# A change to a kernel

A Trainium2 kernel in raw Bass. Each change is traced through the code before it is run; then its result is given, and at the end why.

## The inputs

From the reference program:

~~~python
kernel_name = 'mk_seq_preln_d2_jaxref_r4_d866c9'
~~~

The reference program's inputs, by name, type and shape:

~~~text
L0_attn_x: float32 [16, 512, 256]
L0_attn_w_qkv: float32 [256, 768]
L0_attn_b_qkv: float32 [768]
L0_attn_w_out: float32 [256, 256]
L0_attn_b_out: float32 [256]
L0_ffn_U1: float32 [256, 64]
L0_ffn_V1: float32 [64, 1024]
L0_ffn_b1: float32 [1024]
L0_ffn_U2: float32 [1024, 64]
L0_ffn_V2: float32 [64, 256]
L0_ffn_b2: float32 [256]
L1_attn_Wqkv: float32 [16, 48]
L1_attn_bqkv: float32 [48]
L1_attn_Wr: float32 [256, 256]
L1_attn_br: float32 [256]
L1_ffn_w_up: float32 [1024, 256]
L1_ffn_w_down: float32 [256, 1024]
~~~

## The kernel

This version passes the check below. Parts that the changes do not touch are left out, as marked.

~~~python
from contextlib import ExitStack
import numpy as np
import concourse.bass as bass
from concourse import mybir
F32 = mybir.dt.float32
BF16 = mybir.dt.bfloat16
ALU = mybir.AluOpType
ACT = mybir.ActivationFunctionType
AX_X = mybir.AxisListType.X
P = 128
Q_PARTS = (0, 0, 1, 0, 2, 1)
K_PARTS = (0, 1, 0, 2, 0, 1)
# ... lines 13 to 18 left out
B_COLS = 640 + 8 * 128
# ... lines 20 to 36 left out
        for part in range(3):
# ... lines 38 to 42 left out
    def wait_ge(self, sem, value):
        name = sem.name
        if value > self.passed.get(name, 0):
            self.e.wait_ge(sem, value)
            self.passed[name] = value
def semaphores(nc, ctx, stage, names):
    return {n: ctx.enter_context(nc.semaphore(f"{stage}_{n}")) for n in names.split()}
class Net:
    def __init__(self, nc, ctx, B, L, D):
        self.nc, self.B, self.L, self.D = nc, B, L, D
        self.T = L // P
        sb = lambda n, s, d=F32: ctx.enter_context(nc.sbuf_tensor(n, s, d))
# ... lines 55 to 63 left out
        self.banks = [ctx.enter_context(nc.psum_tensor(f"bank{i}", [P, 512], F32)) for i in range(8)]
# ... lines 65 to 94 left out
    for pair in range(2):
# ... lines 96 to 101 left out
UNITS = units_of_group()
N_UNITS = len(UNITS)
# ... lines 104 to 106 left out
ATTEND = ((3,), (2,), (1, 0))
BACK_LAG = 10
TURN_SLOT = 3
S_BUFS, INV_BUFS, PROB_BUFS = 11, 3, 13
# ... lines 111 to 117 left out
def attended_by(n):
    g, u = divmod(n, N_UNITS)
    part = max(k for k, blocks in enumerate(ATTEND) for _, ib, _ in UNITS[u] if ib in blocks)
# ... lines 121 to 146 left out
        half, at = divmod(n, HALF_UNITS)
# ... lines 148 to 155 left out
class AttentionWeights:
    def __init__(self, net, ctx, kind, args):
        self.net, self.kind, self.args = net, kind, args
        sb = lambda n, s: ctx.enter_context(net.nc.sbuf_tensor(f"{kind}_{n}", s, F32))
        D = net.D
# ... lines 161 to 171 left out
    def load(self, q):
        a, D = self.args, self.net.D
# ... lines 174 to 190 left out
def load_start(net, ctx, x_dram, cf_dram, cb_dram, weights):
    nc = net.nc
    net.x_loaded = [ctx.enter_context(nc.semaphore(f"x{b}_loaded")) for b in range(net.B)]
    s = semaphores(nc, ctx, "start", "const_b const_f")
    with nc.sbuf_tensor("stage_b", [P, B_COLS], F32) as stage, nc.Block() as block:
# ... lines 196 to 223 left out
    g, at = divmod(n - RATIO_GROUP, N_UNITS)
    return g if at == 0 and 0 <= g < groups else None
def ratio_row_at(n, rows):
    for step, at in enumerate(RATIO_ROW):
# ... lines 228 to 243 left out
def ratio_attention(net, w):
    nc, B, L, D, T = net.nc, net.B, net.L, net.D, net.T
    halves, total = 2 * B, 2 * B * HALF_UNITS
    post = ratio_post_uses(total)
    with ExitStack() as ctx:
        s = semaphores(nc, ctx, "ratio", RATIO_SEMS)
        sb = lambda n, sh, d=F32: ctx.enter_context(nc.sbuf_tensor(f"ratio_{n}", sh, d))
        qs = sb("q_stack", [P, 2, HALF, L], BF16)
        ks = sb("k_stack", [P, 2, HALF, L], BF16)
        xnT = sb("xn_T", [P, 2, L])
        xn = sb("xn", [P, 2, D])
# ... lines 255 to 268 left out
        sq = sb("squares", [P, 2, L])
# ... lines 270 to 276 left out
        den_bank, dot_banks, exp_banks, o_bank, prep_bank, post_bank = bk[0], bk[1:3], bk[3:5], bk[5], bk[6], bk[7]
        sides = "qk"
        gathered = lambda half: (s[f"gathered{half % 2}"], 16 * 14 * (half // 2 + 1))
        def pe(q):
            e = q.e
            def turn_x(b, pair):
                use = ratio_prep(b, f"x{pair}")
                q.wait_ge(s["xn"], 2 * b + pair + 1)
                q.wait_ge(s["prep_read"], use - 1)
                turn_blocks(e, prep_bank, lambda t: xn[:, t % 2, :], pair, net.ident).then_inc(s["prep_filled"])
# ... lines 287 to 349 left out
            def turn_row(b, pair):
                q.wait_ge(s["post_read"], post["turned", b, pair] - 1)
# ... lines 352 to 372 left out
            for n in range(total + 2 * HALF_UNITS):
# ... lines 374 to 390 left out
                g, part = divmod(n - BACK_LAG - N_UNITS, N_UNITS)
                if 0 <= g < total // N_UNITS and part < len(ATTEND):
# ... lines 393 to 395 left out
                    attend(e, g, part, o_bank, values_ones, prob).then_inc(s["attended"])
        def act(q):
            e = q.e
            def inverse_root(n):
                wd = width(UNITS[n % N_UNITS])
                to = inv[:, n % INV_BUFS, 0:wd]
                q.wait_ge(s["denoms"], n + 1)
                q.wait_ge(s["ratio"], n - INV_BUFS + 1)
                e.activation(to, den_bank[:, 0:wd], ACT.Ln, scale=-2.0, bias=net.eps_ratio[:, :]).then_inc(s["log_den"])
                q.wait_ge(s["log_den"], n + 1)
                e.activation(to, to, ACT.Exp, scale=-0.5).then_inc(s["inv_root"])
# ... lines 407 to 412 left out
            def root(b):
# ... lines 414 to 417 left out
                e.activation(net.rstd[:, cols], net.rstd[:, cols], ACT.Exp, scale=-0.5).then_inc(s["rstd"])
            def keep_x(b, pair):
                q.wait_ge(s["prep_filled"], ratio_prep(b, f"x{pair}"))
                e.activation(xnT[:, :, pair * 256:(pair + 1) * 256],
                             prep_bank[:, :].rearrange("p (c t) -> p c t", c=2), ACT.Copy).then_inc(s["prep_read"])
            def split(half, side):
# ... lines 424 to 428 left out
                e.activation(parts[:, side, 0, :], prep_bank[:, :], ACT.Identity, bias=bias).then_inc(s["hi"])
                q.wait_ge(s["prep_filled"], ratio_prep(b - 1, f"n{m}") if b else 0)
                e.activation(sq[:, side, :], prep_bank[:, :], ACT.Square, bias=bias).then_inc(s["squares"])
            def norm(half):
# ... lines 433 to 436 left out
                e.activation(n_parts[:, 0, :], prep_bank[0:64, :], ACT.Copy).then_inc(s["norm_hi"])
            def keep_row(b, pair):
                q.wait_ge(s["post_filled"], post["turned", b, pair])
                e.activation(oT[:, :, :], post_bank[:, :].rearrange("p (c t) -> p c t", c=2), ACT.Copy).then_inc(s["post_read"])
# ... lines 441 to 465 left out
        def dve(q):
            e = q.e
            def normal(b, pair):
                q.wait_ge(net.x_loaded[b], 16)
                q.wait_ge(s["rstd"], b + 1)
                q.wait_ge(s["bn_aggr"], b + 1)
                q.wait_ge(s["prep_filled"], ratio_prep(b, "x0") if pair else ratio_prep(b - 1, "x1") if b else 0)
                for tt in range(2):
                    t = b * T + 2 * pair + tt
                    i = e.tensor_scalar(xn[:, tt, :], net.x[:, t, :], net.mean_var[:, t, 0:1],
                                        net.rstd[:, t:t + 1], ALU.subtract, ALU.mult)
                i.then_inc(s["xn"])
            def split(half, side):
# ... lines 479 to 481 left out
                e.scalar_tensor_tensor(out=rest[:, :], in0=prep_bank[:, :], scalar=w.bias_qk[:, 2 * side + m:2 * side + m + 1],
                                       in1=parts[:, side, 0, :], op0=ALU.add, op1=ALU.subtract).then_inc(s["prep_read"])
# ... lines 484 to 486 left out
            def norm(half):
                q.wait_ge(s["norm_hi"], half + 1)
                q.wait_ge(s["norm_lo"], half)
                e.tensor_tensor(n_rest[:, :], prep_bank[0:64, :], n_parts[:, 0, :], ALU.subtract).then_inc(s["prep_read"])
# ... lines 491 to 505 left out
            def ratio(n):
# ... lines 507 to 510 left out
                e.tensor_tensor(scores[:, n % S_BUFS, 0:wd], dot_banks[n % 2][:, 0:wd], inv[:, n % INV_BUFS, 0:wd],
                                ALU.mult).then_inc(s["ratio"])
# ... lines 513 to 529 left out
            def finish_group(g):
# ... lines 531 to 538 left out
                if b:
                    q.wait_ge(s["post_filled"], post["turned", b - 1, 1])
                e.tensor_tensor(out, view[:, :, :, 0:HD], rec[:, :, :].unsqueeze(3).to_broadcast([P, T, GROUP, HD]),
                                ALU.mult).then_inc(s["post_read"])
            def add_row(b, pair):
# ... lines 544 to 546 left out
                e.tensor_tensor(xs, post_bank[:, :].rearrange("p (t d) -> p t d", t=2), xs, ALU.add).then_inc(s["post_read"])
# ... lines 548 to 565 left out
            for n in range(total + 2 * HALF_UNITS):
# ... lines 567 to 584 left out
                g, part = divmod(n - BACK_LAG - N_UNITS, N_UNITS)
                if 0 <= g < total // N_UNITS and part == len(ATTEND) - 1:
                    keep_group(g)
        def pool(q):
            e = q.e
            def split(half, side):
                q.wait_ge(s["mid"], 2 * half + side + 1)
                e.tensor_tensor(parts[:, side, 2, :], rest[:, :], parts[:, side, 1, :], ALU.subtract).then_inc(s["lo"])
            def norm(half):
                q.wait_ge(s["norm_mid"], half + 1)
                e.tensor_tensor(n_parts[:, 2, :], n_rest[:, :], n_parts[:, 1, :], ALU.subtract).then_inc(s["norm_lo"])
            def split_maxima(pair):
                ms = pair % M_BUFS
                part = lambda k: m_parts[:, ms, 8 * k:8 * k + 8]
                q.wait_ge(s["maxima"], (pair + 1) * PAIR_UNITS)
                e.tensor_scalar(neg[:, ms, :], mx[:, ms, :], -1.0, None, ALU.mult).then_inc(s["m_neg"])
# ... lines 601 to 605 left out
                e.tensor_copy(part(0), neg[:, ms, :]).then_inc(s["m_hi"])
                q.wait_ge(s["m_hi"], pair + 1)
                e.tensor_tensor(m_rest[:, :], neg[:, ms, :], part(0), ALU.subtract).then_inc(s["m_rest"])
                q.wait_ge(s["m_rest"], pair + 1)
                e.tensor_copy(part(1), m_rest[:, :]).then_inc(s["m_mid"])
                q.wait_ge(s["m_mid"], pair + 1)
                e.tensor_tensor(part(2), m_rest[:, :], part(1), ALU.subtract).then_inc(s["m_lo"])
# ... lines 613 to 623 left out
            for n in range(total + 2 * HALF_UNITS):
# ... lines 625 to 631 left out
                if step == 0:
                    q.wait_ge(w.sem, w.loaded)
                    q.wait_ge(s["xn"], 2 * b + 2)
                    e.tensor_tensor(net.xb(b), net.xb(b), w.bias_o[:, :].unsqueeze(1).to_broadcast([P, T, D]),
                                    ALU.add).then_inc(s["x_bias"])
        def sp(q):
            e = q.e
            def send_parts(half, side):
# ... lines 640 to 643 left out
                for part in range(3):
                    e.dma_start(part_dram[side][half % 2][part].rearrange("d h t -> h d t"),
                                parts[:, side, part, :]).then_inc(s[f"parts_{sides[side]}"], 16)
# ... lines 647 to 653 left out
            def gather_parts(half):
# ... lines 655 to 659 left out
                for stack, side, order in ((qs, 0, Q_PARTS), (ks, 1, K_PARTS)):
                    for strip, part in enumerate(order):
                        e.dma_start(stack[strip * HD:(strip + 1) * HD, st, :, :],
                                    part_dram[side][st][part]).then_inc(sem, 16)
# ... lines 664 to 710 left out
def zeroed_attention(net, w):
    nc, B, L, D, T = net.nc, net.B, net.L, net.D, net.T
    halves, total = 2 * B, 2 * B * HALF_UNITS
    post = post_uses(total)
    with ExitStack() as ctx:
        s = semaphores(nc, ctx, "zeroed", ZEROED_SEMS)
        sb = lambda n, sh, d=F32: ctx.enter_context(nc.sbuf_tensor(f"zeroed_{n}", sh, d))
        qs = sb("q_stack", [P, 2, HALF, L], BF16)
        ks = sb("k_stack", [P, 2, HALF, L], BF16)
        xnT = sb("xn_T", [P, 2, L])
        xn = sb("xn", [P, 2, D])
# ... lines 722 to 742 left out
        dot_banks, exp_banks, o_bank, prep_bank, post_bank = bk[0:3], bk[3:5], bk[5], bk[6], bk[7]
# ... lines 744 to 746 left out
        def pe(q):
            e = q.e
            def turn_x(b, pair):
                q.wait_ge(s["xn"], 2 * b + pair + 1)
                q.wait_ge(s["prep_read"], zeroed_prep(b, f"x{pair}") - 1)
                turn_blocks(e, prep_bank, lambda t: xn[:, t % 2, :], pair, net.ident).then_inc(s["prep_filled"])
            def project(half, side):
# ... lines 754 to 756 left out
                e.matmul(prep_bank[:, :], w.w_in[:, side, :], xnT[:, m, :], start=True, stop=True).then_inc(s["prep_filled"])
# ... lines 758 to 807 left out
            def turn_row(b, pair):
                q.wait_ge(s["o_tok"], 4 * b + 4)
                q.wait_ge(s["post_read"], post["turned", b, pair] - 1)
# ... lines 811 to 818 left out
            def prepare(half, at):
                b, m = divmod(half, 2)
                if m == 0 and at in TURN_AT:
                    turn_x(b, TURN_AT.index(at))
# ... lines 823 to 830 left out
            for n in range(total + HALF_UNITS):
# ... lines 832 to 845 left out
                g, part = divmod(n - BACK_LAG - N_UNITS, N_UNITS)
                if 0 <= g < total // N_UNITS and part < len(ATTEND):
# ... lines 848 to 850 left out
                    attend(e, g, part, o_bank, values_ones, prob).then_inc(s["attended"])
        def act(q):
            e = q.e
            def root(b):
# ... lines 855 to 858 left out
                e.activation(net.rstd[:, cols], net.rstd[:, cols], ACT.Exp, scale=-0.5).then_inc(s["rstd"])
            def keep_x(b, pair):
                q.wait_ge(s["prep_filled"], zeroed_prep(b, f"x{pair}"))
                e.activation(xnT[:, :, pair * 256:(pair + 1) * 256],
                             prep_bank[:, :].rearrange("p (c t) -> p c t", c=2), ACT.Copy).then_inc(s["prep_read"])
            def split(half, side):
# ... lines 865 to 868 left out
                e.activation(parts[:, side, 0, :], prep_bank[:, :], ACT.Identity, bias=w.bias_qk[:, side:side + 1]).then_inc(s["hi"])
            def keep_suffix(b, pair):
                q.wait_ge(s["prep_filled"], zeroed_prep(b, f"s{pair}"))
                q.wait_ge(s["masked_part"], 4 * (b - 1))
                e.activation(suffix[:, b % 2, 2 * pair:2 * pair + 2, :], prep_bank[:, :].rearrange("p (t d) -> p t d", t=2),
                             ACT.Copy).then_inc(s["prep_read"])
            def masked_weight(pair):
# ... lines 876 to 878 left out
                e.activation(c_masked[:, ms, :], neg[:, ms, :], ACT.Exp, scale=0.25).then_inc(s["c_masked"])
            def exponential(n):
# ... lines 881 to 884 left out
                e.activation(prob[:, n % PROB_BUFS, 0:wd], exp_banks[n % 2][:, 0:wd], ACT.Exp, scale=0.25).then_inc(s["prob"])
            def keep_group(g):
# ... lines 887 to 889 left out
                e.activation(o_group[:, g % 2, :], o_bank[:, :], ACT.Copy).then_inc(s["o_group"])
            def keep_row(b, pair):
                q.wait_ge(s["post_filled"], post["turned", b, pair])
                e.activation(oT[:, :, :], post_bank[:, :].rearrange("p (c t) -> p c t", c=2), ACT.Copy).then_inc(s["post_read"])
            def prepare(half, at):
# ... lines 895 to 897 left out
                if m == 0 and at in TURN_AT:
                    keep_x(b, TURN_AT.index(at))
# ... lines 900 to 906 left out
            for n in range(total + HALF_UNITS):
# ... lines 908 to 916 left out
                g, part = divmod(n - BACK_LAG - N_UNITS, N_UNITS)
                if 0 <= g < total // N_UNITS and part == len(ATTEND) - 1:
                    keep_group(g)
        def dve(q):
            e = q.e
            def normal(b, pair):
                q.wait_ge(s["rstd"], b + 1)
                q.wait_ge(s["bn_aggr"], b + 1)
                q.wait_ge(s["prep_filled"], zeroed_prep(b, "x0") if pair else zeroed_prep(b - 1, "x1") if b else 0)
                for tt in range(2):
                    t = b * T + 2 * pair + tt
                    i = e.tensor_scalar(xn[:, tt, :], net.x[:, t, :], net.mean_var[:, t, 0:1],
                                        net.rstd[:, t:t + 1], ALU.subtract, ALU.mult)
                i.then_inc(s["xn"])
            def split(half, side):
# ... lines 932 to 934 left out
                e.scalar_tensor_tensor(out=rest[:, :], in0=prep_bank[:, :], scalar=w.bias_qk[:, side:side + 1],
                                       in1=parts[:, side, 0, :], op0=ALU.add, op1=ALU.subtract).then_inc(s["prep_read"])
# ... lines 937 to 939 left out
            def values(half, pair):
# ... lines 941 to 946 left out
                for tt in range(2):
                    i = e.tensor_tensor(values_ones[:, half % 2, 2 * pair + tt, :, 0:HD], by_head(prep_bank[:, tt * P:(tt + 1) * P]),
                                        by_head(w.bias_v[:, m * P:(m + 1) * P]), ALU.add)
# ... lines 950 to 958 left out
            def split_maxima(pair, step):
                ms = pair % M_BUFS
                part = lambda k: m_parts[:, ms, 8 * k:8 * k + 8]
                if step == 0:
                    q.wait_ge(s["maxima"], (pair + 1) * PAIR_UNITS)
                    q.wait_ge(s["c_masked"], pair - M_BUFS + 1)
                    e.tensor_scalar(neg[:, ms, :], mx[:, ms, :], 0.0, -1.0, ALU.max, ALU.mult).then_inc(s["m_neg"])
                if step == 1:
# ... lines 967 to 969 left out
                    e.tensor_copy(part(0), neg[:, ms, :]).then_inc(s["m_hi"])
                if step == 2:
                    q.wait_ge(s["m_hi"], pair + 1)
                    e.tensor_tensor(m_rest[:, 0, :], neg[:, ms, :], part(0), ALU.subtract).then_inc(s["m_rest0"])
                if step == 3:
                    q.wait_ge(s["m_rest0"], pair + 1)
                    e.tensor_copy(part(1), m_rest[:, 0, :]).then_inc(s["m_mid"])
                if step == 4:
                    q.wait_ge(s["m_mid"], pair + 1)
                    e.tensor_tensor(m_rest[:, 1, :], m_rest[:, 0, :], part(1), ALU.subtract).then_inc(s["m_rest1"])
                if step == 5:
                    q.wait_ge(s["m_rest1"], pair + 1)
                    e.tensor_copy(part(2), m_rest[:, 1, :]).then_inc(s["m_lo"])
# ... lines 983 to 986 left out
            def finish_group(g):
# ... lines 988 to 994 left out
                e.tensor_tensor(rec[:, :, :], view[:, :, :, HD], cnt, ALU.add).then_inc(s["den_sum"])
                e.tensor_tensor(sums, view[:, :, :, 0:HD], sums, ALU.add).then_inc(s["post_read"])
# ... lines 997 to 1000 left out
                if b:
                    q.wait_ge(s["post_filled"], post["turned", b - 1, 1])
                e.tensor_tensor(out, sums, rec[:, :, :].unsqueeze(3).to_broadcast([P, T, GROUP, HD]), ALU.mult).then_inc(s["o_tok"])
            def add_row(b, pair):
# ... lines 1005 to 1007 left out
                e.tensor_tensor(xs, post_bank[:, :].rearrange("p (t d) -> p t d", t=2), xs, ALU.add).then_inc(s["post_read"])
            def prepare(half, at):
# ... lines 1010 to 1012 left out
                if m == 0 and at in XN_AT:
                    normal(b, XN_AT.index(at))
# ... lines 1015 to 1044 left out
        def pool(q):
            e = q.e
            def split(half, side):
                q.wait_ge(s["mid"], 2 * half + side + 1)
                e.tensor_tensor(parts[:, side, 2, :], rest[:, :], parts[:, side, 1, :], ALU.subtract).then_inc(s["lo"])
# ... lines 1050 to 1057 left out
            def masked_part(g):
# ... lines 1059 to 1062 left out
                for k in range(2):
                    c = c_masked[:, (2 * g + k) % M_BUFS, :].rearrange("p (h t) -> p t h", h=2)
                    sums = suffix[:, b % 2, :, gb * 64 + k * 32:gb * 64 + (k + 1) * 32]
                    e.tensor_tensor(num[:, g % 2, :, 2 * k:2 * k + 2, :], sums.rearrange("p t (h d) -> p t h d", h=2),
                                    c.unsqueeze(3).to_broadcast([P, T, 2, HD]), ALU.mult)
                    i = e.tensor_tensor(c_cnt[:, g % 2, :, 2 * k:2 * k + 2], c,
                                        net.cf[:, F_COUNT:F_COUNT + T].unsqueeze(2).to_broadcast([P, T, 2]), ALU.mult)
# ... lines 1070 to 1078 left out
            for n in range(total + HALF_UNITS):
# ... lines 1080 to 1082 left out
                if half and half % 2 == 0 and at == ROW_AT:
                    b = half // 2 - 1
                    q.wait_ge(w.sem, w.loaded)
                    q.wait_ge(s["xn"], 2 * b + 2)
                    e.tensor_tensor(net.xb(b), net.xb(b), w.bias_o[:, :].unsqueeze(1).to_broadcast([P, T, D]),
                                    ALU.add).then_inc(s["x_bias"])
                g, part = divmod(n - BACK_LAG - N_UNITS, N_UNITS)
                if 0 <= g < total // N_UNITS and part == len(ATTEND) - 1:
                    masked_part(g)
        def sp(q):
# ... lines 1093 to 1100 left out
            def gather(half):
# ... lines 1102 to 1106 left out
                for stack, side, order in ((qs, 0, Q_PARTS), (ks, 1, K_PARTS)):
                    for strip, part in enumerate(order):
                        e.dma_start(stack[strip * HD:(strip + 1) * HD, st, :, :],
                                    part_dram[side][st][part].rearrange("(h d) t -> d h t", d=HD)).then_inc(sem, 16)
# ... lines 1111 to 1122 left out
        with nc.Block() as block:
            @block.sync
            def _(e):
                sp(Seq(e))
            @block.scalar
            def _(e):
                act(Seq(e))
            @block.vector
            def _(e):
                dve(Seq(e))
            @block.gpsimd
            def _(e):
                pool(Seq(e))
            @block.tensor
            def _(e):
                pe(Seq(e))
F = 1024
FC = F // P
# ... lines 1141 to 1152 stand in the diff
    nc, B, L, D, T = net.nc, net.B, net.L, net.D, net.T
    n_slots = B * FC
    PREP_AT = {"xa": 1, "xb": 2, "rank": 3}
    W_FIRST, TURNS = 17, 16
    def weight_step(n):
        b, f = divmod(n, FC)
        if b < B - 1:
            return 4 * b + f - 4 if f >= 4 else -1
        return 4 * (B - 1) + f if f < FC else -1
    order = [(0, "xa"), (0, "xb"), (0, "rank")]
    for n in range(n_slots):
        b, f = divmod(n, FC)
        for what, at in PREP_AT.items():
            if b + 1 < B and f == at:
                order.append((b + 1, what))
        k = weight_step(n)
        if k in (5, 10):
            order.append(("sum", k // 10))
# ... lines 1171 to 1174 left out
    with ExitStack() as ctx:
        sb = lambda n, s, d=F32: ctx.enter_context(nc.sbuf_tensor(n, s, d))
        sems = semaphores(nc, ctx, "lowrank", """std scale xn prep_filled prep_read weights x_bias up gelu down
            rank_out post_filled post_read """ + TERNARY_SEMS)
        s = sems
        scale = sb("lowrank_x_scale", [P, B * T])
        xn = sb("lowrank_xn", [P, 2, D])
        xnT = sb("lowrank_xn_T", [P, 2, 2, L])
        hidden = sb("lowrank_hidden", [P, H_BUFS, L])
        u1 = sb("lowrank_u1", [P, 2, RANK])
        v1 = sb("lowrank_v1", [RANK, F])
        u2 = sb("lowrank_u2", [P, FC, RANK])
        v2 = sb("lowrank_v2_twice", [P, D])
        b1 = sb("lowrank_b1", [P, FC])
        b2 = sb("lowrank_b2", [P, D])
        rank_in = sb("lowrank_rank_in", [RANK, 2, L])
        rank_sums = sb("lowrank_rank_out", [P, 2, L])
        n_w = F * D // P
# ... lines 1193 to 1196 left out
        bk = net.banks
        h_banks, prep_bank, post_bank, down_banks = bk[0:2], bk[2], bk[3], bk[4:8]
        loaded = 16 * 7
        turns = [(0, row, col) for col in range(2) for row in range(0, 8, 2)] + [(1, 0, col) for col in range(8)]
        def pe(q):
            e = q.e
            def turn_x(b, pair):
                q.wait_ge(s["xn"], 2 * b + pair + 1)
                q.wait_ge(s["prep_read"], prep[b, ("xa", "xb")[pair]] - 1)
                turn_blocks(e, prep_bank, lambda t: xn[:, t % 2, :], pair, net.ident).then_inc(s["prep_filled"])
            def rank(b):
                q.wait_ge(s["weights"], loaded)
                q.wait_ge(s["prep_read"], prep[b, "rank"] - 1)
                for c in range(2):
                    i = e.matmul(prep_bank[0:RANK, :], u1[:, c, :], xnT[:, b % 2, c, :], start=(c == 0), stop=(c == 1))
                i.then_inc(s["prep_filled"])
            def prepare(b, f):
                if f in (1, 2):
                    turn_x(b, f - 1)
                if f == 3:
                    rank(b)
            def quantise(step):
                if step in (5, 10):
                    k = step // 10
                    q.wait_ge(s["w_abs_row"], k + 1)
                    q.wait_ge(s["prep_read"], prep["sum", k] - 1)
# ... lines 1223 to 1229 stand in the diff
                        i = e.transpose(prep_bank[:, j * P:(j + 1) * P],
                                        w_pos[:, k, (row + j) * cols + col * P:(row + j) * cols + (col + 1) * P], net.ident)
                    i.then_inc(s["prep_filled"])
            def up(n):
                b, f = divmod(n, FC)
                q.wait_ge(s["prep_read"], prep[b, "rank"])
                q.wait_ge(s["gelu"], n - 1)
                e.matmul(h_banks[n % 2][:, :], v1[:, f * P:(f + 1) * P], rank_in[:, b % 2, :],
                         start=True, stop=True).then_inc(s["up"])
            def down(n):
                b, f = divmod(n, FC)
                q.wait_ge(s["gelu"], n + 1)
                q.wait_ge(s["rank_out"], b - 3)
                for k in range(2):
                    i = e.matmul(down_banks[b % 4][k * RANK:(k + 1) * RANK, :], u2[:, f - 1 + k, :],
                                 hidden[:, (n - 1 + k) % H_BUFS, :], start=(f == 1), stop=(f == FC - 1), skip_group_check=True)
                i.then_inc(s["down"])
            def out(b, pair):
                q.wait_ge(s["rank_out"], b + 1)
                q.wait_ge(s["post_read"], post(b, pair) - 1)
                for tt in range(2):
                    t = 2 * pair + tt
                    i = e.matmul(post_bank[:, tt * D:(tt + 1) * D], rank_sums[:, b % 2, t * P:(t + 1) * P], v2[:, :],
# ... lines 1253 to 1256 left out
            for n in range(n_slots + FC):
                b, f = divmod(n, FC)
                if n < n_slots:
                    up(n)
                m = n - DOWN_LAG
                if 0 <= m < n_slots and m % 2:
                    down(m)
                if b + 1 < B:
                    prepare(b + 1, f)
                if n < n_slots:
# ... lines 1267 to 1269 left out
        def act(q):
            e = q.e
            e.activation(scale[:, :], net.mean_var[:, :, 1], ACT.Sqrt, bias=net.eps_ln[:, :]).then_inc(s["std"])
            for n in range(n_slots):
                b, f = divmod(n, FC)
                q.wait_ge(s["weights"], loaded)
                q.wait_ge(s["up"], n + 1)
                q.wait_ge(s["down"], (n - H_BUFS) // 2 + 1)
                e.activation(hidden[:, n % H_BUFS, :], h_banks[n % 2][:, :], ACT.Gelu_apprx_tanh,
                             bias=b1[:, f:f + 1]).then_inc(s["gelu"])
                step = weight_step(n) - W_FIRST
                if 0 <= step < TURNS:
                    k, row, col = turns[step]
                    q.wait_ge(s["prep_filled"], prep["turn", step])
                    dst = (ternary.up, ternary.down)[k]
                    e.activation(dst[:, col, row * P:(row + 2) * P], prep_bank[:, 0:2 * P], ACT.Copy).then_inc(s["prep_read"])
        def dve(q):
            e = q.e
            def normal(b, pair):
                q.wait_ge(s["scale"], 1)
                q.wait_ge(s["prep_filled"], prep[b, "xa"] if pair else prep[b - 1, "xb"] if b else 0)
                for tt in range(2):
                    t = b * T + 2 * pair + tt
                    i = e.tensor_scalar(xn[:, tt, :], net.x[:, t, :], net.mean_var[:, t, 0:1], scale[:, t:t + 1],
                                        ALU.subtract, ALU.mult)
                i.then_inc(s["xn"])
            def keep_x(b, pair):
                q.wait_ge(s["prep_filled"], prep[b, ("xa", "xb")[pair]])
                if b >= 2:
                    q.wait_ge(s["prep_read"], prep[b - 2, "rank"])
                e.tensor_copy(xnT[:, b % 2, :, pair * 256:(pair + 1) * 256],
                              prep_bank[:, :].rearrange("p (c t) -> p c t", c=2)).then_inc(s["prep_read"])
            def keep_rank(b):
                q.wait_ge(s["prep_filled"], prep[b, "rank"])
                q.wait_ge(s["up"], (b - 1) * FC)
                e.tensor_copy(rank_in[:, b % 2, :], prep_bank[0:RANK, :]).then_inc(s["prep_read"])
            def prepare(b, f):
                if f in (1, 2):
                    keep_x(b, f - 1)
                if f < 2:
                    normal(b, f)
                if f == 3:
                    keep_rank(b)
            def quantise(step):
                if step in (1, 3):
                    k = step // 2
                    q.wait_ge(s[("up_loaded", "down_loaded")[k]], 16)
                    e.scalar_tensor_tensor(out=w_pos[:, k, :], in0=w_loaded[:, k, :], scalar=-1.0, in1=w_loaded[:, k, :],
                                           op0=ALU.mult, op1=ALU.max).then_inc(s["w_abs"])
                if step in (2, 4):
                    k = step // 2 - 1
                    q.wait_ge(s["w_abs"], k + 1)
                    e.tensor_reduce(w_th[:, k, 0:1], w_pos[:, k, :], AX_X, ALU.add).then_inc(s["w_abs_row"])
                if step in (5, 10):
                    k = step // 10
                    q.wait_ge(s["prep_filled"], prep["sum", k])
                    e.tensor_scalar(w_th[:, k, 1:2], prep_bank[:, 0:1], 1.0 / (F * D), 0.5, ALU.mult, ALU.mult).then_inc(s["prep_read"])
                    q.wait_ge(s["prep_read"], prep["sum", k])
                    e.tensor_scalar(w_th[:, k, 2:3], w_th[:, k, 1:2], -1.0, None, ALU.mult).then_inc(s["neg_threshold"])
            def keep_sums(b):
                q.wait_ge(s["down"], 4 * b + 4)
                q.wait_ge(s["post_filled"], 2 * (b - 1))
                e.tensor_copy(rank_sums[:, b % 2, :], down_banks[b % 4][:, :]).then_inc(s["rank_out"])
            def add(b, pair):
# ... lines 1334 to 1336 left out
                e.tensor_tensor(xs, post_bank[:, :].rearrange("p (t d) -> p t d", t=2), xs, ALU.add).then_inc(s["post_read"])
            zeroed.zero(q)
            q.wait_ge(s["std"], 1)
            e.reciprocal(scale[:, :], scale[:, :]).then_inc(s["scale"])
            for f in range(4):
                prepare(0, f)
            for n in range(n_slots + FC):
                b, f = divmod(n, FC)
                if b + 1 < B:
                    prepare(b + 1, f)
                if n < n_slots:
# ... lines 1348 to 1350 left out
                if b and f in (4, 5):
                    add(b - 1, f - 4)
        def pool(q):
            e = q.e
            def bias(b):
                q.wait_ge(s["weights"], loaded)
                q.wait_ge(s["xn"], 2 * b + 2)
                e.tensor_tensor(net.xb(b), net.xb(b), b2[:, :].unsqueeze(1).to_broadcast([P, T, D]), ALU.add).then_inc(s["x_bias"])
            def quantise(step):
                k, i = divmod(step - 5, 5)
                if k not in (0, 1):
                    return
                w, pos, neg = w_loaded[:, k, :], w_pos[:, k, :], w_neg[:, k, :]
                if i == 0:
                    q.wait_ge(s["prep_read"], prep["sum", k])
                    e.tensor_scalar(pos, w, w_th[:, k, 1:2], None, ALU.is_gt).then_inc(s["w_above"])
                    q.wait_ge(s["neg_threshold"], k + 1)
                    e.tensor_scalar(neg, w, w_th[:, k, 2:3], None, ALU.is_lt).then_inc(s["w_below"])
                if i == 2:
# ... lines 1370 to 1381 stand in the diff
                if b + 1 < B and f == 3:
                    bias(b + 1)
                quantise(weight_step(n))
        def sp(q):
            e = q.e
            e.dma_start(u1[:, :, :], args["U1"].rearrange("(c p) r -> p c r", p=P)).then_inc(s["weights"], 16)
            e.dma_start(v1[:, :], args["V1"]).then_inc(s["weights"], 16)
            e.dma_start(u2[:, :, :], args["U2"].rearrange("(f p) r -> p f r", p=P)).then_inc(s["weights"], 16)
            for k in range(2):
                e.dma_start(v2[k * RANK:(k + 1) * RANK, :], args["V2"]).then_inc(s["weights"], 16)
            e.dma_start(b1[:, :], args["b1"].rearrange("(f p) -> p f", p=P), allow_slow_non_contiguous=True).then_inc(s["weights"], 16)
            e.dma_start(b2[:, :], args["b2"].partition_broadcast(P)).then_inc(s["weights"], 16)
            for k, (name, rows) in enumerate((("w_up", 8), ("w_down", 2))):
                e.dma_start(w_loaded[:, k, :].rearrange("p (g n) -> p g n", g=rows),
                            ternary.args[name].rearrange("(g p) n -> p g n", p=P)).then_inc(s[("up_loaded", "down_loaded")[k]], 16)
            zeroed.load(q)
        with nc.Block() as block:
            @block.sync
            def _(e):
                sp(Seq(e))
            @block.scalar
            def _(e):
                act(Seq(e))
            @block.vector
            def _(e):
                dve(Seq(e))
            @block.gpsimd
            def _(e):
                pool(Seq(e))
# ... lines 1411 to 1428 stand in the diff
        bk = net.banks
        h_banks, prep_bank, post_bank, down_banks = bk[0:2], bk[2], bk[3], bk[4:8]
        summed = lambda n: (n // FC) * (FC - 1) + n % FC
        def pe(q):
# ... lines 1433 to 1456 stand in the diff
                q.wait_ge(s["h_rms"], b)
                for t in range(T):
                    i = e.matmul(post_bank[:, t:t + 1], total[:, b % 2, t * P:(t + 1) * P], net.ones[:, 0:1],
                                 start=True, stop=True)
                i.then_inc(s["h_rows"])
            turn_x(0, 0)
            turn_x(0, 1)
            for n in range(n_slots + FC):
# ... lines 1465 to 1488 stand in the diff
        def dve(q):
            e = q.e
            def normal(b, pair):
                q.wait_ge(s["scale"], 2)
                q.wait_ge(s["turned"], 2 * b + pair)
                for tt in range(2):
                    t = b * T + 2 * pair + tt
# ... lines 1496 to 1518 stand in the diff
                e.tensor_scalar(out, out, 1e-8, None, ALU.add).then_inc(s["h_rms_eps"])
                q.wait_ge(s["h_rms_eps"], b + 1)
                e.reciprocal(out, out).then_inc(s["h_scale"])
                q.wait_ge(s["h_scale"], b + 1)
                q.wait_ge(s["down"], (b + 1) * FC)
                for t in range(T):
                    xs = net.x[:, b * T + t, :]
                    i = e.scalar_tensor_tensor(out=xs, in0=down_banks[2 * (b % 2) + t // 2][:, (t % 2) * D:(t % 2 + 1) * D],
                                               scalar=hs[:, b % 2, t:t + 1], in1=xs, op0=ALU.mult, op1=ALU.add)
                i.then_inc(s["x_added"])
            q.wait_ge(s["std"], 1)
            e.reciprocal(scale[:, :], scale[:, :]).then_inc(s["scale"])
            q.wait_ge(s["std"], 2)
            q.wait_ge(s["scale"], 1)
            e.tensor_tensor(rms[:, :], rms[:, :], scale[:, :], ALU.mult).then_inc(s["rms"])
            q.wait_ge(s["rms"], 1)
            e.tensor_scalar(rms[:, :], rms[:, :], 1e-8, None, ALU.add).then_inc(s["rms"])
            q.wait_ge(s["rms"], 2)
# ... lines 1537 to 1556 stand in the diff
            for n in range(n_slots):
                b, f = divmod(n, FC)
                if f:
                    q.wait_ge(s["h_squared"], n + 1)
                    if f > 1:
                        q.wait_ge(s["h_summed"], summed(n) - 1)
                    e.tensor_tensor(total[:, b % 2, :], total[:, b % 2, :], sq[:, n % 2, :], ALU.add).then_inc(s["h_summed"])
        def sp(q):
            e = q.e
            for b in range(B):
                q.wait_ge(s["x_added"], b + 1)
                e.dma_start(result[b].rearrange("(t p) d -> p t d", p=P), net.xb(b)).then_inc(s["stored"], 16)
            q.wait_ge(s["stored"], 16 * B)
            e.nop()
        with nc.Block() as block:
            @block.sync
            def _(e):
                sp(Seq(e))
# ... lines 1575 to 1586 left out
def two_layer_kernel(nc, a, out):
    B, L, D = a["L0_attn_x"].shape
    with ExitStack() as ctx:
        net = Net(nc, ctx, B, L, D)
# ... lines 1591 to 1596 left out
        ternary = TernaryWeights(net, ctx, {k: a[f"L1_ffn_{k}"] for k in ("w_up", "w_down")})
        zeroed = AttentionWeights(net, ctx, "zeroed", {
            "w_in": a["L1_attn_Wqkv"], "b_in": a["L1_attn_bqkv"],
            "w_o": a["L1_attn_Wr"], "b_o": a["L1_attn_br"]})
        lowrank_feed_forward(net, {k: a[f"L0_ffn_{k}"] for k in ("U1", "V1", "b1", "U2", "V2", "b2")}, ternary, zeroed)
        zeroed_attention(net, zeroed)
        ternary_feed_forward(net, ternary, out)
# ... lines 1604 to 1620 left out
~~~

## The check

Each version is built for the chip and then run in the instruction-level simulator with its race detector on. The run must end, and the outputs must be finite and agree with the reference within bounds. A version can fail by a data race, a semaphore race, a deadlock, NaN or inf, wrong values, a read of memory that it has not written, or a refusal by the build. The simulator fills memory that was never written with NaN and refuses most reads of bytes that still belong to an earlier tile. The race detector takes semaphore waits and drains, with what follows from them, as order. Queue order serves between TensorE's matmuls and transposes, except in the row-tile case below; on another engine it does not order a compute instruction's write after an earlier compute instruction's read, whatever the distance. It also counts as data races, when nothing orders them, two engines on one PSUM bank and 32-partition quadrant, reads included; two matmuls from different row tiles of one tiling mode into one bank and quadrant; and two Pool instructions in which different Q7 cores both read or both write the same 16 partitions, the cores being counted from each operand's start partition. A wait on an engine's compute instruction covers its earlier compute instructions. Most reads of SBUF or PSUM bytes last written under another tensor's name are refused, padding included.

## Change 1, to the kernel above

~~~diff
--- before.py
+++ after.py
@@ -1141,12 +1141,11 @@
 RANK = 64
 DOWN_LAG = 2
 H_BUFS = 4
-TERNARY_SEMS = """up_loaded down_loaded w_abs w_abs_row w_abs_sum threshold neg_threshold w_above w_below w_t
-    w_t_less w_q"""
+TERNARY_SEMS = "up_loaded down_loaded w_abs w_abs_row neg_threshold w_above w_below w_t"
 class TernaryWeights:
     def __init__(self, net, ctx, args):
         self.net, self.args = net, args
-        sb = lambda n, s: ctx.enter_context(net.nc.sbuf_tensor(f"ternary_{n}", s, F32))
+        sb = lambda n, s: ctx.enter_context(net.nc.sbuf_tensor(f"ternary_{n}", s, BF16))
         self.up = sb("w_up_T", [P, 2, F])
         self.down = sb("w_down_T", [P, FC, net.D])
 def lowrank_feed_forward(net, args, ternary, zeroed):
@@ -1223,7 +1222,7 @@
                     e.matmul(prep_bank[:, 0:1], net.ones, w_th[:, k, 0:1], start=True, stop=True).then_inc(s["prep_filled"])
                 if W_FIRST <= step < W_FIRST + TURNS:
                     k, row, col = turns[step - W_FIRST]
-                    q.wait_ge(s["w_q"], k + 1)
+                    q.wait_ge(s["w_t"], k + 1)
                     q.wait_ge(s["prep_read"], prep["turn", step - W_FIRST] - 1)
                     cols = (2, 8)[k] * P
                     for j in range(2):
@@ -1370,12 +1369,6 @@
                     q.wait_ge(s["w_above"], k + 1)
                     q.wait_ge(s["w_below"], k + 1)
                     e.tensor_tensor(pos, pos, neg, ALU.subtract).then_inc(s["w_t"])
-                if i == 3:
-                    q.wait_ge(s["w_t"], k + 1)
-                    e.tensor_tensor(pos, pos, w, ALU.subtract).then_inc(s["w_t_less"])
-                if i == 4:
-                    q.wait_ge(s["w_t_less"], k + 1)
-                    e.tensor_tensor(pos, pos, w, ALU.add).then_inc(s["w_q"])
             bias(0)
             for n in range(n_slots):
                 b, f = divmod(n, FC)
@@ -1411,18 +1404,21 @@
             @block.tensor
             def _(e):
                 pe(Seq(e))
+T_LAG = 3
 def ternary_feed_forward(net, ternary, result):
     nc, B, L, D, T = net.nc, net.B, net.L, net.D, net.T
     n_slots = B * FC
     with ExitStack() as ctx:
         sb = lambda n, s, d=F32: ctx.enter_context(nc.sbuf_tensor(f"ternary_{n}", s, d))
-        s = semaphores(nc, ctx, "ternary", """std scale rms xn turned xnT up gelu h_squared h_summed down h_rows h_rms
-            h_rms_eps h_scale x_added stored""")
+        s = semaphores(nc, ctx, "ternary", """std scale rms xn turned x_hi x_rest x_mid x_lo up gelu h_hi h_squared h_rest h_mid h_lo
+            h_summed down h_rows h_rms h_rms_eps h_scale x_added stored""")
         scale = sb("x_scale", [P, B * T])
         rms = sb("x_rms", [P, B * T])
         xn = sb("xn", [P, 2, D])
-        xnT = sb("xn_T", [P, 2, 2, L])
-        hidden = sb("hidden", [P, H_BUFS, L])
+        x_parts = sb("x_parts", [P, 2, 3, 2, L], BF16)
+        x_rest = sb("x_rest", [P, 2, L // 2])
+        h_parts = sb("h_parts", [P, H_BUFS, 3, L], BF16)
+        h_rest = sb("h_rest", [P, 2, L])
         sq = sb("squares", [P, 2, L])
         total = sb("square_sum", [P, 2, L])
         hs = sb("h_scale", [P, 2, T])
@@ -1433,24 +1429,29 @@
             e = q.e
             def turn_x(b, pair):
                 q.wait_ge(s["xn"], 2 * b + pair + 1)
-                q.wait_ge(s["xnT"], 2 * b + pair)
+                q.wait_ge(s["x_rest"], 2 * b + pair)
                 turn_blocks(e, prep_bank, lambda t: xn[:, t % 2, :], pair, net.ident).then_inc(s["turned"])
             def up(n):
                 b, f = divmod(n, FC)
-                q.wait_ge(s["xnT"], 2 * b + 2)
-                q.wait_ge(s["gelu"], n - 1)
+                q.wait_ge(s["x_lo"], 2 * b + 2)
+                q.wait_ge(s["h_rest"], n - 1)
+                q.wait_ge(s["h_squared"], n - 1)
                 for c in range(2):
-                    i = e.matmul(h_banks[n % 2][:, :], ternary.up[:, c, f * P:(f + 1) * P], xnT[:, b % 2, c, :],
-                                 start=(c == 0), stop=(c == 1))
+                    for part in range(3):
+                        i = e.matmul(h_banks[n % 2][:, :], ternary.up[:, c, f * P:(f + 1) * P], x_parts[:, b % 2, part, c, :],
+                                     start=(c == 0 and part == 0), stop=(c == 1 and part == 2))
                 i.then_inc(s["up"])
             def down(n):
                 b, f = divmod(n, FC)
                 banks = down_banks[2 * (b % 2):2 * (b % 2) + 2]
-                q.wait_ge(s["gelu"], n + 1)
+                q.wait_ge(s["h_lo"], n + 1)
                 q.wait_ge(s["x_added"], b - 1)
                 for t in range(T):
-                    i = e.matmul(banks[t // 2][:, (t % 2) * D:(t % 2 + 1) * D], hidden[:, n % H_BUFS, t * P:(t + 1) * P],
-                                 ternary.down[:, f, :], start=(f == 0 and t % 2 == 0), stop=(f == FC - 1), skip_group_check=True)
+                    for part in range(3):
+                        i = e.matmul(banks[t // 2][:, (t % 2) * D:(t % 2 + 1) * D],
+                                     h_parts[:, n % H_BUFS, part, t * P:(t + 1) * P], ternary.down[:, f, :],
+                                     start=(f == 0 and t % 2 == 0 and part == 0), stop=(f == FC - 1 and part == 2),
+                                     skip_group_check=True)
                 i.then_inc(s["down"])
             def row_sums(b):
                 q.wait_ge(s["h_summed"], (b + 1) * (FC - 1))
@@ -1465,24 +1466,50 @@
                 b, f = divmod(n, FC)
                 if n < n_slots:
                     up(n)
-                if 0 <= n - DOWN_LAG < n_slots:
-                    down(n - DOWN_LAG)
-                if b + 1 < B and f in (1, 2):
-                    turn_x(b + 1, f - 1)
-                if b and f == 2:
+                if 0 <= n - T_LAG < n_slots:
+                    down(n - T_LAG)
+                if b + 1 < B and f in (1, 3):
+                    turn_x(b + 1, f // 2)
+                if b and f == 3:
                     row_sums(b - 1)
         def act(q):
             e = q.e
+            def keep_x(b, pair):
+                q.wait_ge(s["turned"], 2 * b + pair + 1)
+                q.wait_ge(s["up"], (b - 1) * FC)
+                e.activation(x_parts[:, b % 2, 0, :, pair * 256:(pair + 1) * 256],
+                             prep_bank[:, :].rearrange("p (c t) -> p c t", c=2), ACT.Copy).then_inc(s["x_hi"])
+            def gelu(n):
+                q.wait_ge(s["up"], n + 1)
+                e.activation(h_banks[n % 2][:, :], h_banks[n % 2][:, :], ACT.Gelu).then_inc(s["gelu"])
+            def high_part(n):
+                q.wait_ge(s["gelu"], n + 1)
+                q.wait_ge(s["down"], n - H_BUFS + 1)
+                e.activation(h_parts[:, n % H_BUFS, 0, :], h_banks[n % 2][:, :], ACT.Copy).then_inc(s["h_hi"])
+            def square(n):
+                b, f = divmod(n, FC)
+                to = sq[:, n % 2, :]
+                if f == 0:
+                    q.wait_ge(s["h_rows"], b - 1)
+                    to = total[:, b % 2, :]
+                else:
+                    used = n - 4 if f == 2 else n - 2
+                    if used > 0:
+                        q.wait_ge(s["h_summed"], summed(used))
+                e.activation(to, h_banks[n % 2][:, :], ACT.Square).then_inc(s["h_squared"])
             e.activation(scale[:, :], net.mean_var[:, :, 1], ACT.Sqrt, bias=net.eps_ln[:, :]).then_inc(s["std"])
             e.activation(rms[:, :], net.mean_var[:, :, 1], ACT.Sqrt).then_inc(s["std"])
+            keep_x(0, 0)
+            keep_x(0, 1)
             for n in range(n_slots + FC):
                 b, f = divmod(n, FC)
                 if n < n_slots:
-                    q.wait_ge(s["up"], n + 1)
-                    q.wait_ge(s["down"], n - H_BUFS + 1)
-                    q.wait_ge(s["h_squared"], n - H_BUFS + 1)
-                    e.activation(hidden[:, n % H_BUFS, :], h_banks[n % 2][:, :], ACT.Gelu).then_inc(s["gelu"])
-                if b and f == 3:
+                    gelu(n)
+                    high_part(n)
+                    square(n)
+                if b + 1 < B and f in (1, 3):
+                    keep_x(b + 1, f // 2)
+                if b and f == 4:
                     q.wait_ge(s["h_rows"], b)
                     q.wait_ge(s["x_added"], b - 2)
                     e.activation(hs[:, (b - 1) % 2, :], post_bank[:, 0:T], ACT.Sqrt, scale=1.0 / F).then_inc(s["h_rms"])
@@ -1496,23 +1523,31 @@
                     i = e.tensor_scalar(xn[:, tt, :], net.x[:, t, :], net.mean_var[:, t, 0:1], scale[:, t:t + 1],
                                         ALU.subtract, ALU.mult)
                 i.then_inc(s["xn"])
-            def keep_x(b, pair):
-                q.wait_ge(s["turned"], 2 * b + pair + 1)
+            def split_x(b, pair):
+                at = 2 * b + pair
+                part = lambda k: x_parts[:, b % 2, k, :, pair * 256:(pair + 1) * 256]
+                q.wait_ge(s["x_hi"], at + 1)
                 q.wait_ge(s["up"], (b - 1) * FC)
-                e.tensor_copy(xnT[:, b % 2, :, pair * 256:(pair + 1) * 256],
-                              prep_bank[:, :].rearrange("p (c t) -> p c t", c=2)).then_inc(s["xnT"])
-            def square(n):
-                b, f = divmod(n, FC)
-                h = hidden[:, n % H_BUFS, :]
-                q.wait_ge(s["gelu"], n + 1)
-                if f == 0:
-                    q.wait_ge(s["h_rows"], b - 1)
-                    e.tensor_tensor(total[:, b % 2, :], h, h, ALU.mult).then_inc(s["h_squared"])
-                    return
-                used = n - 4 if f == 2 else n - 2
-                if used > 0:
-                    q.wait_ge(s["h_summed"], summed(used))
-                e.tensor_tensor(sq[:, n % 2, :], h, h, ALU.mult).then_inc(s["h_squared"])
+                q.wait_ge(s["x_lo"], at)
+                e.tensor_tensor(x_rest[:, :, :], prep_bank[:, :].rearrange("p (c t) -> p c t", c=2), part(0),
+                                ALU.subtract).then_inc(s["x_rest"])
+                q.wait_ge(s["x_rest"], at + 1)
+                e.tensor_copy(part(1), x_rest[:, :, :]).then_inc(s["x_mid"])
+                q.wait_ge(s["x_mid"], at + 1)
+                e.tensor_tensor(part(2), x_rest[:, :, :], part(1), ALU.subtract).then_inc(s["x_lo"])
+            def split_rest(n):
+                q.wait_ge(s["h_hi"], n + 1)
+                q.wait_ge(s["h_lo"], n - 1)
+                e.tensor_tensor(h_rest[:, n % 2, :], h_banks[n % 2][:, :], h_parts[:, n % H_BUFS, 0, :],
+                                ALU.subtract).then_inc(s["h_rest"])
+            def split_mid(n):
+                q.wait_ge(s["h_rest"], n + 1)
+                q.wait_ge(s["down"], n - H_BUFS + 1)
+                e.tensor_copy(h_parts[:, n % H_BUFS, 1, :], h_rest[:, n % 2, :]).then_inc(s["h_mid"])
+            def split_low(n):
+                q.wait_ge(s["h_mid"], n + 1)
+                e.tensor_tensor(h_parts[:, n % H_BUFS, 2, :], h_rest[:, n % 2, :], h_parts[:, n % H_BUFS, 1, :],
+                                ALU.subtract).then_inc(s["h_lo"])
             def finish(b):
                 out = hs[:, b % 2, :]
                 q.wait_ge(s["h_rms"], b + 1)
@@ -1537,20 +1572,23 @@
             e.reciprocal(rms[:, :], rms[:, :]).then_inc(s["rms"])
             q.wait_ge(s["rms"], 3)
             e.tensor_tensor(scale[:, :], scale[:, :], rms[:, :], ALU.mult).then_inc(s["scale"])
-            normal(0, 0)
-            keep_x(0, 0)
-            normal(0, 1)
-            keep_x(0, 1)
+            for pair in range(2):
+                normal(0, pair)
+                split_x(0, pair)
             for n in range(n_slots + FC):
                 b, f = divmod(n, FC)
                 if n < n_slots:
-                    square(n)
+                    split_rest(n)
+                if 0 <= n - 1 < n_slots:
+                    split_low(n - 1)
+                if n < n_slots:
+                    split_mid(n)
                 if b + 1 < B:
-                    if f in (1, 2):
-                        keep_x(b + 1, f - 1)
-                    if f < 2:
-                        normal(b + 1, f)
-                if b and f == 3:
+                    if f in (0, 2):
+                        normal(b + 1, f // 2)
+                    if f in (1, 3):
+                        split_x(b + 1, f // 2)
+                if b and f == 4:
                     finish(b - 1)
         def pool(q):
             e = q.e
~~~

### Trace

1. The diff, in order.
   - `TERNARY_SEMS` loses w_abs_sum, threshold, w_t_less and w_q. The `TernaryWeights` tiles `up` and `down` become BF16.
   - The PE `quantise` waits on `w_t` instead of `w_q`. Pool steps i == 3 and i == 4 are removed.
   - `T_LAG = 3`. New tiles `x_parts`, `x_rest`, `h_parts`, `h_rest` and their semaphores. `xnT` and `hidden` are gone.
   - PE: `turn_x` waits on x_rest. `up` and `down` use three parts, and lag and turn slots move.
   - Act: `keep_x`, in-place `gelu`, `high_part` and `square` on `h_banks[n % 2]`; the h_rms step moves to f == 4.
   - DVE: `split_x`, `split_rest`, `split_mid`, `split_low`; the loop is reordered and `finish` moves to f == 4.

2. Quantising. Pool i == 2 does `pos - neg`, giving -1, 0 or 1, and increments w_t: k = 0 gives 1, k = 1 gives 2. The removed steps computed (t - w) + w, which is t up to rounding, so values stay close. The PE transposes at step 17 and later wait for `w_t` >= k + 1, which covers w_above and w_below as well. The last writer of `w_pos` is now the w_t instruction. The removed names are used in no printed line. Closed.

3. BF16 weights. Act copies `prep_bank[:, 0:2 * P]` into a BF16 SBUF tile. The restriction on narrow writes into PSUM does not touch this copy, and -1, 0, 1 are exact in BF16. Both operands of the new matmuls are BF16: `ternary.up` with `x_parts`, and `h_parts` with `ternary.down`. Legal.

4. Space. `x_parts` is 2*3*2*512*2 = 12288 bytes per partition against 8192 for `xnT` (L = 512). `h_parts` is 4*3*512*2 = 12288 against 8192. `x_rest` adds 2048 and `h_rest` 4096. The weights shrink by 8192 bytes. Net growth is about 6 KiB in this stage only; the full total cannot be formed from the printed lines.

5. The x path. PE `turn_x(0,0)` needs xn 1 and increments turned to 1. Act `keep_x(0,0)` waits turned 1, reads `prep_bank`, increments x_hi. DVE `split_x` waits x_hi 1, so the two reads of the bank are ordered, and increments x_rest. PE `turn_x(0,1)` waits x_rest 1, which follows both readers. `x_rest` is rewritten only after x_lo >= at, which follows x_mid. For b = 2, `keep_x` waits up >= 8, all reads of `x_parts[:, 0]` by b = 0. Closed by those waits.

6. Deadlock in the x path? In the loop at n = 1, DVE did `normal(1,0)` at n = 0, PE turns at f = 1 after `up(1)`, act keeps at f = 1 after `square(1)`, DVE splits at f = 1. At f = 3 the PE waits xn 4 from DVE at n = 2, and x_rest 3 from n = 1. `up(8)` waits x_lo 4 from n = 3. No cycle.

7. The h path, progress. `up(n)` waits h_rest n - 1 and h_squared n - 1: slot n - 2 is finished. At n = 5, `high_part(5)` waits down 2, that is `down(1)`, issued at PE trip 4 and needing h_lo 2, given by DVE at trip 2. The last: `down(n_slots - 1)` is issued at n_slots + 2 and waits h_lo n_slots, given at DVE trip n_slots. Each of these increments comes from an earlier trip.

8. `finish(b-1)` at f == 4 waits h_rms from act at f == 4, which waits h_rows from PE at f == 3, which waits 7b sums from Pool. It also waits down 8b, the last being issued at n = 8b + 2. `down(8b)` waits x_added b - 1, given at trip 8(b-1) + 4. Progress holds.

9. Does the in-place `gelu` race with the PE? It waits up n + 1, and the next writer `up(n + 2)` waits h_rest n + 1 and h_squared n + 1, so the bank is free of both readers by then. `high_part` waits gelu n + 1. `square(n)` reads after `high_part`, whose own wait covers gelu. Closed.

10. Are the two readers of `h_banks[n % 2]` ordered with each other? Take n = 0. Act issues `e.activation(h_parts[:, n % H_BUFS, 0, :], h_banks[n % 2][:, :], ACT.Copy).then_inc(s["h_hi"])` and next `e.activation(to, h_banks[n % 2][:, :], ACT.Square).then_inc(s["h_squared"])`. DVE `split_rest(0)` waits `s["h_hi"], n + 1` = 1 and `s["h_lo"]` at -1, then reads `h_banks[0]`. The h_hi increment precedes `square(0)`, so it says nothing about it. `square(0)` waits `s["h_rows"], b - 1` = -1, which is no wait; nothing there names h_rest. So both reads of bank 0, all four quadrants, become free at the same moment.

11. Could an indirect wait order them? For n = 9 (b = 1, f = 1) `square` waits h_summed `summed(7)` = 7, which comes from Pool adds of slot 7 and earlier, not from `split_rest(9)`. `split_rest(9)` waits h_hi 10 and h_lo 8, which are before `square(9)`. In the other direction, DVE never waits on h_squared; only PE and Pool do. The last slot is the same. The pair stays open on every slot.

12. The Trainium skill's PSUM page counts ScalarE and VectorE reads of one bank and quadrant at once as a collision, reads included, and recommends guarding by bank and quadrant. The check counts the same. Different columns would not matter, and here the addresses are identical.

13. The remaining SBUF places. `h_rest[:, n % 2]` is rewritten after h_lo n - 1, the low split of n - 2. Part 1 waits down n - 3, and part 2 follows it on the DVE through h_mid. `sq` reuse is guarded by h_summed. These hold.

14. Weighing. No hang or refusal appears in the printed lines, and the values would be accurate. The unordered ScalarE `square(n)` against VectorE `split_rest(n)` on one bank is structural from slot 0. The forecast is a data race reported as a PSUM bank conflict.

Verdict before the run: it fails with a data race (chance of passing: 4 in 100).

### Result

The version failed with a data race.

~~~text
PsumBankConflict: PSUM bank conflict (core 0): DVE READ(bank0) and the earlier Activation READ(bank0) both use PSUM bank 0, partitions 0-31, and nothing orders them: the earlier instruction is Activation instruction #3352 and engine DVE is only synchronized with Activation instructions through #3351.
Prior Instruction I-52366 : ACT Activation out=[dt.float32@ternary_square_sum_set:[[1024, 128], [1, 512]]] in=[dt.float32@bank0_set:[[512, 128], [1, 512]], 0, 1, 0] func=ActivationFunctionType.Square  update:S[ternary_h_squared]++1
Current Instruction I-53360 : DVE TensorTensor wait:S[ternary_h_hi]>=1 out=[dt.float32@ternary_h_rest_set:[[1024, 128], [1, 512]]] in=[dt.float32@bank0_set:[[512, 128], [1, 512]], dt.bfloat16@ternary_h_parts_set:[[6144, 128], [1, 512]]] op=AluOpType.subtract  update:S[ternary_h_rest]++1
~~~

## Trying a fix

Steps 10 to 12 found it: Activation #3352 is `square(0)` reading bank0, while DVE's `ternary_h_hi` >= 1 reaches only #3351, `high_part(0)`. `split_rest(n)` must wait `h_squared` n + 1; `square(n)` waits on no DVE step of slot n, so this adds no cycle.

~~~diff
--- before.py
+++ after.py
@@ -1537,5 +1537,5 @@
                 e.tensor_tensor(part(2), x_rest[:, :, :], part(1), ALU.subtract).then_inc(s["x_lo"])
             def split_rest(n):
-                q.wait_ge(s["h_hi"], n + 1)
+                q.wait_ge(s["h_squared"], n + 1)
                 q.wait_ge(s["h_lo"], n - 1)
                 e.tensor_tensor(h_rest[:, n % 2, :], h_banks[n % 2][:, :], h_parts[:, n % H_BUFS, 0, :],
~~~

`square(n)` follows `high_part(n)` on Activation, so `h_squared` n + 1 covers both the bank read and the part 0 write. `square` needs only Pool sums of slot n - 2 or older and older row sums, so progress holds. The wait counts match one increment per slot. The remaining risk is a fault hidden behind the first report, in the numerics or a left-out line; the printed reuse waits hold. Chance of passing: 90 in 100.

The patched version passed the check.

The run confirms that the `h_squared` wait orders the two reads and that progress, space and values pass; the patched version was not run on a chip. It cures the fault and gives up the overlap of `square(n)` with `split_rest(n)`. No other place needs mending: the `h_squared` wait in `up` is now implied by its `h_rest` wait, which is harmless.

## Why change 1 failed

The rule that decides is the check's: two engines on one bank and quadrant need an order, reads included. Before the change ScalarE alone read `h_banks`, and squaring read `hidden` in SBUF. The results on a chip could be wrong when the reads overlap: the Trainium skill's PSUM page measured such reads as `PSUM_COLLISION`, status 1004, mostly with wrong data read. This kernel on a chip: not run.

The trace in hindsight. Steps 10 and 11 decided it and hold, and the message names exactly their pair. Recounted and right: the net 6144 bytes of step 4, `down(1)` at PE trip 4 in step 7, and `summed(7)` = 7 in step 11. The first result does not by itself test steps 5 to 8 to their end, since that run stopped at the conflict. The patched version's pass settles the doubts on space, progress and values for this check, because it keeps every other line of the failing version and replaces only the `h_hi` wait of `split_rest`. The trace named no second fault. Step 4 left the full space total open because its lines are left out; the verdict did not use it.

To carry over. When a change makes a second engine use a PSUM bank and quadrant, check that each of its accesses there is ordered, one way or the other, with each access of the first engine, reads included. A wait on the instruction that produced the data does not cover a later read of the bank by that same engine.
